# A change to a kernel

A Trainium2 kernel in raw Bass. Each change is traced through the code before it is run; then its result is given, and at the end why.

## The inputs

The reference program's inputs, by name, type and shape:

~~~text
L0_attn_hidden_states: float32 [4, 256, 512]
L0_attn_Wqkv: float32 [512, 544]
L0_attn_Wo: float32 [512, 512]
L0_ffn_qweight_gu: uint32 [64, 2752]
L0_ffn_qzeros_gu: uint32 [4, 344]
L0_ffn_scales_gu: float32 [4, 2752]
L0_ffn_g_idx_gu: int32 [512]
L0_ffn_qweight_down: uint32 [172, 512]
L0_ffn_qzeros_down: uint32 [10, 64]
L0_ffn_scales_down: float32 [10, 512]
L0_ffn_g_idx_down: int32 [1376]
~~~

## The kernel

This version passes the check below. Parts that the changes do not touch are left out, as marked.

~~~python
from contextlib import ExitStack
import numpy as np
import concourse.bass as bass
from concourse import mybir
F32 = mybir.dt.float32
F32R = mybir.dt.float32r
BF16 = mybir.dt.bfloat16
I32 = mybir.dt.int32
U32 = mybir.dt.uint32
ALU = mybir.AluOpType
ACT = mybir.ActivationFunctionType
AX_X = mybir.AxisListType.X
P = 128
EPS = 1e-5
def alibi_slopes(n):
    cp2 = 2 ** int(np.floor(np.log2(n)))
    base = 2.0 ** (-2.0 ** (-(np.log2(cp2) - 3)))
    return [float(np.float32(v)) for v in base ** np.arange(1, n + 1, dtype=np.float64)]
class Steps:
    def __init__(self, eng, sem, base=0):
        self.eng, self.sem, self.base, self.n = eng, sem, base, 0
    def did(self, ins):
        ins.then_inc(self.sem, 1)
        self.n += 1
    def wait(self):
        self.eng.wait_ge(self.sem, self.base + self.n)
def macaron_block(nc, x_in, w_qkv, w_o, qw_gu, qz_gu, sc_gu, gi_gu, qw_d, qz_d, sc_d, gi_d, out):
    B, S, D = x_in.shape
    T = B * S
    HD = (w_qkv.shape[1] - D) // 2
    NH = D // HD
    F = qw_d.shape[0] * 8
    G_GU, G_D = sc_gu.shape[0], sc_d.shape[0]
    TT = T // P
    KT = D // P
    NJ = (F + P - 1) // P
    HALF = 4 * P
    NHALF = T // HALF
    JA = 3
    FA, FB = JA * P, F - JA * P
    NG = NH // 4
    SLOPES = alibi_slopes(NH)
    RC = 2 * F + D
    KC = D + F
    EARLY = 3 * P
    assert (D, HD, S, TT % 4, NHALF) == (512, 16, 2 * P, 0, 2)
    def jw(j):
        return min(P, F - j * P)
    x_tiles = x_in.rearrange("b (t p) d -> (b t) p d", p=P)
    out_tiles = out.rearrange("b (t p) d -> (b t) p d", p=P)
    spill = nc.dram_tensor("gate_up_tail", (P, 2 * KT * 2 * FB), F32, kind="Internal").ap()
    at = [(nc.sbuf_base + 31) // 32 * 32]
    def place(name, shape, dt, size):
        t = nc.alloc_sbuf_tensor_at(name, shape, dt, offset=at[0])
        n = int(np.prod(shape[1:])) * size
        at[0] += (n + 31) // 32 * 32
        return t
    x = place("x", [P, TT, D], F32, 4)
    w_a = place("w_a", [P, 2, KT, 2, FA], F32R, 4)
    w_d = place("w_d", [P, 2, NJ, D], F32R, 4)
    xt_at = at[0]
    xt = place("xt", [P, 2, KT, HALF], F32R, 4)
    xn = place("xn", [P, 2, D], F32, 4)
    ident = place("ident", [P, P], F32, 4)
    dist = place("dist", [P, 3, P], F32, 4)
    pid = place("pid", [P, 4], I32, 4)
    shifts = place("shifts", [P, 1], I32, 4)
    row32 = place("row32", [P, 1], F32, 4)
    headmask = place("headmask", [P, 4], F32, 4)
    hsel = place("hsel", [P, 1], F32, 4)
    stats = place("stats", [P, 4, 6], F32, 4)
    mv = place("mv", [P, TT, 2], F32, 4)
    rstd = place("rstd", [P, TT], F32, 4)
    nwt = place("nwt", [P, 2, 4], F32, 4)
    nmax = place("nmax", [P, 4, 4], F32, 4)
    dq_at = at[0]
    table = place("table", [P, RC], BF16, 2)
    onehot = place("onehot", [P, KC], BF16, 2)
    raw = place("raw", [P, 4, 512], I32, 4)
    wf = place("wf", [P, 2, 512], F32, 4)
    ff_at = at[0] = max(at[0], dq_at + 4 * (KT * (D + 9 * HD) + KT * D + KT * S))
    sil = place("sil", [P, 2, HALF], F32, 4)
    hf = place("hf", [P, 2, HALF], F32, 4)
# ... lines 84 to 94 left out
    at[0] = dq_at
    wqkv = place("wqkv", [P, KT, D + 9 * HD], F32, 4)
    wo = place("wo", [P, KT, D], F32, 4)
    xa = place("xa", [P, KT, S], F32, 4)
    assert at[0] <= ff_at
    at[0] = ff_at
    sc = place("sc", [P, 4, 4 * P], F32, 4)
    at_t = place("at_t", [P, 2, KT, S], F32, 4)
    assert at[0] <= tail_at
    qp = place("qp", [P, 2, NG, S], F32R, 4)
    kp = place("kp", [P, 2, 2, 4, S], F32R, 4)
    vp = place("vp", [P, 2, 2, 4 * (64 + HD)], F32, 4)
    pt = place("pt", [P, 2, 12 * P], F32, 4)
    rden = place("rden", [P, 2, S], F32, 4)
    sums = place("sums", [P, 2, 8], F32, 4)
    inv = place("inv", [P, 2, 8], F32, 4)
    inv16 = place("inv16", [P, 2, 8, HD], F32, 4)
    assert at[0] <= top, (at[0], top)
    assert top <= nc.sbuf_usable_end, (top, nc.sbuf_usable_end)
    ctx = ExitStack()
    with ctx:
        bank = [ctx.enter_context(nc.psum_tensor(f"bank{n}", [P, 512], F32)) for n in range(8)]
        acc = bank[0:4]
        gate_ps, up_ps, z_ps, s_ps = bank[4], bank[5], bank[6], bank[7]
        def sem(name):
            return ctx.enter_context(nc.semaphore(name))
# ... lines 121 to 156 left out
        h_lo = sem("h_lo_ready")
        down_ok = sem("down_done")
        x_upd = sem("x_updated")
        vp_set = sem("v_blocks_set")
        a_xt = sem("attn_xt_ready")
        a_kv = sem("kv_projected")
        a_q = sem("q_projected")
        a_qhi = sem("q_hi_ready")
        a_qlo = sem("q_lo_ready")
        a_khi = sem("k_hi_padded")
        a_klo = sem("k_lo_padded")
        a_vp = sem("v_padded")
        a_s = sem("scores_done")
        a_sb = sem("scores_biased")
        a_max = sem("max_ready")
        a_exp = sem("exp_done")
        a_pt = sem("exp_transposed")
        a_ptc = sem("exp_t_copied")
        a_pv = sem("pv_done")
# ... lines 176 to 183 left out
        NC = 3 * NJ
        LAST = NG * B - 1
        early_gu = slice(0, EARLY)
        strips = vp[:, :, :, :].rearrange("p b k (h n) -> p b k h n", n=64 + HD)
        def tile_no(kind, s, t):
            return {"ffn": 4 * s + t + (8 if s >= 2 else 0), "attn": 8 + 2 * s + t}[kind]
        def chunk(c):
            if c < 2:
                return 0, c
            if c == NC - 1:
                return NJ - 1, 2
            j, kind = divmod(c - 2, 3)
            return (j, 2) if kind == 2 else (j + 1, kind)
        chunk_no = {chunk(c): c for c in range(NC)}
        def w_gu(part, kt, gu, j):
            if j < JA:
                return w_a[:, part, kt, gu, j * P:(j + 1) * P]
            return w_b[:, part, kt, gu, (j - JA) * P:(j - JA) * P + jw(j)]
        def dq_dst(part, c):
            j, kind = chunk(c)
            if kind == 2:
                return w_d[0:jw(j), part, j, :]
            if j < JA:
                return w_a[:, part, 2 * kind:2 * kind + 2, :, j * P:(j + 1) * P]
            return w_b[:, part, 2 * kind:2 * kind + 2, :, (j - JA) * P:(j - JA) * P + jw(j)]
        def chunk_of(buf, c):
            j, kind = chunk(c)
            if kind == 2:
                return buf[0:jw(j), 0:D]
            return buf[:, 0:4 * jw(j)].rearrange("p (k g n) -> p k g n", k=2, g=2)
        def gu_cols(t, cols):
            return t[:, 0:2 * F].rearrange("p (g n) -> p g n", g=2)[:, :, cols]
        @block.sync
        def _(sp):
            def load_raw(c):
                j, kind = chunk(c)
                if c >= 4:
                    sp.wait_ge(dq_mul, c - 3)
                if kind == 2:
                    src = bass.AP(qw_d.tensor, j * (P // 8) * D, [[D, jw(j) // 8], [0, 8], [1, D]])
                    sp.dma_start(raw[0:jw(j), c % 4, :], src).then_inc(raw_in[c % 4], 16)
                    return
                for k in range(2):
                    for g in range(2):
                        row0 = (2 * kind + k) * (P // 8)
                        src = bass.AP(qw_gu.tensor, row0 * 2 * F + g * F + j * P,
                                      [[2 * F, P // 8], [0, 8], [1, jw(j)]])
                        n = (2 * k + g) * jw(j)
                        sp.dma_start(raw[:, c % 4, n:n + jw(j)], src).then_inc(raw_in[c % 4], 16)
            for t in range(4):
                sp.dma_start(x[:, t, :], x_tiles[t]).then_inc(x_in_s[t], 16)
            sp.dma_start(gint[:, D:KC], bass.AP(gi_d.tensor, 0, [[0, P], [1, F]])).then_inc(gi_d_in, 16)
            for c in range(4):
                load_raw(c)
            for t in range(4, TT):
                sp.dma_start(x[:, t, :], x_tiles[t]).then_inc(x_in_s[4], 16)
            for c in range(4, NC):
                load_raw(c)
            sp.wait_ge(w_lo, NC)
            qkv_rows = w_qkv.rearrange("(k p) n -> p k n", p=P)
            sp.dma_start(wqkv[:, :, 0:D], qkv_rows[:, :, 0:D]).then_inc(aw_in, 16)
            sp.dma_start(wqkv[:, :, D + 8 * HD:D + 9 * HD], qkv_rows[:, :, D + HD:D + 2 * HD])\
                .then_inc(aw_in, 16)
            for k in range(KT):
                src = qkv_rows[:, k, D:D + HD].unsqueeze(1).to_broadcast([P, 8, HD])
                sp.dma_start(wqkv[:, k, D:D + 8 * HD].rearrange("p (c n) -> p c n", c=8), src)\
                    .then_inc(aw_in, 16)
            sp.dma_start(wo[:, :, :], w_o.rearrange("(k p) n -> p k n", p=P)).then_inc(aw_in, 16)
            tail = w_b[:, :, :, :, :].bitcast(F32).rearrange("p a k g n -> p (a k g n)")
            sp.dma_start(spill, tail).then_inc(spilled, 16)
            sp.wait_ge(spilled, 16)
            sp.wait_ge(a_pv, LAST + 1)
            sp.wait_ge(a_norm, LAST + 1)
            sp.dma_start(tail, spill).then_inc(refilled, 16)
            sp.wait_ge(refilled, 16)
            for t in range(TT):
                sp.wait_ge(x_upd, TT + t + 1)
                sp.dma_start(out_tiles[t], x[:, t, :]).then_inc(stored, 16)
            sp.wait_ge(stored, 16 * TT)
        @block.gpsimd
        def _(pool):
            st = Steps(pool, pool_step)
            st.did(nc.gpsimd.iota(pid[:, 0:1], [[0, 1]], base=0, channel_multiplier=1))
            nc.gpsimd.memset(zraw[:, :], 0).then_inc(zeroed, 1)
            nc.gpsimd.memset(gu_cols(sraw[0:32, :], slice(EARLY, F)), 0.0).then_inc(zeroed, 1)
            st.did(nc.gpsimd.memset(ident[:, :], 0.0))
            st.did(nc.gpsimd.iota(dist[:, 0, :], [[1, P]], base=0, channel_multiplier=-1,
                                  allow_small_or_imprecise_dtypes=True))
            st.did(nc.gpsimd.iota(dist[:, 1:3, :], [[P, 2], [1, P]], base=-P, channel_multiplier=-1,
                                  allow_small_or_imprecise_dtypes=True))
            st.wait()
            nc.gpsimd.affine_select(out=ident[:, :], in_=ident[:, :], compare_op=ALU.not_equal, fill=1.0,
# ... lines 276 to 298 left out
        def _(act):
            act.wait_ge(zeroed, 1)
            act.dma_start(zraw[96:96 + G_GU, 0:F // 4], qz_gu).then_inc(z_in, 16)
            act.dma_start(zraw[96:96 + G_D, F // 4:RC // 8], qz_d).then_inc(z_in, 16)
            act.dma_start(gint[:, 0:D], bass.AP(gi_gu.tensor, 0, [[0, P], [1, D]])).then_inc(gi_in, 16)
            act.wait_ge(zeroed_a, 2)
            gu3 = sc_gu.rearrange("r (g n) -> r g n", g=2)
            act.dma_start(gu_cols(sraw[0:G_GU, :], early_gu), gu3[:, :, early_gu]).then_inc(sa_in, 16)
            act.dma_start(sraw[0:G_D, 2 * F:RC], sc_d).then_inc(sa_in, 16)
            act.wait_ge(zeroed, 2)
            act.dma_start(gu_cols(sraw[0:G_GU, :], slice(EARLY, F)), gu3[:, :, EARLY:F]).then_inc(sb_in, 16)
            act.wait_ge(z_unpacked, 8)
            nc.scalar.copy(gu_cols(table[96:128, :], early_gu), gu_cols(zint[96:128, :], early_gu))\
                .then_inc(z_tab, 1)
            nc.scalar.copy(table[96:128, 2 * F:RC], zint[96:128, 2 * F:RC]).then_inc(z_tab, 1)
            def xt_high(s, t):
                act.wait_ge(tr_ok, tile_no("ffn", s, t) + 1)
                src = bank[6 + t % 2][:, :].rearrange("p (k n) -> p k n", k=KT)
                nc.scalar.copy(xt[:, 0, :, t * P:(t + 1) * P], src).then_inc(xt_hi, 1)
            def dq_high(c):
                act.wait_ge(dq_mul, c + 1)
                nc.scalar.copy(dq_dst(0, c), chunk_of(wf[:, c % 2, :], c)).then_inc(w_hi, 1)
            def silu(s, j):
                n = NJ * s + j
                act.wait_ge(gate_ok, n + 1)
                if n >= 2:
                    act.wait_ge(h_ok, n - 1)
                nc.scalar.activation(sil[0:jw(j), n % 2, :], gate_ps[0:jw(j), :], ACT.Silu)\
                    .then_inc(sil_ok, 1)
            def h_high(s, j):
                n = NJ * s + j
                act.wait_ge(h_ok, n + 1)
                if n >= 2:
                    act.wait_ge(down_ok, n - 1)
                nc.scalar.copy(hs[0:jw(j), n % 2, 0, :], hf[0:jw(j), n % 2, :]).then_inc(h_hi, 1)
            def x_copy(b):
                for t in range(2):
                    act.wait_ge(tr_ok, tile_no("attn", b, t) + 1)
                    nc.scalar.copy(xa[:, :, t * P:(t + 1) * P],
                                   bank[6 + t][:, :].rearrange("p (k n) -> p k n", k=KT)).then_inc(a_xt, 1)
            def k_high(b):
                act.wait_ge(a_kv, b + 1)
                for h in range(4):
                    nc.scalar.activation(kp[:, b % 2, 0, h, :], bank[6][:, 0:S], ACT.Copy,
                                         scale=headmask[:, h:h + 1]).then_inc(a_khi, 1)
            def q_high(b, i):
                act.wait_ge(a_q, 2 * b + i + 1)
                for g in range(4 * i, 4 * i + 4):
                    src = bank[7 - i][64 * (g % 2):64 * (g % 2) + 64, (g // 2 % 2) * S:(g // 2 % 2 + 1) * S]
                    nc.scalar.activation(qp[0:64, b % 2, g, :], src, ACT.Copy, scale=HD ** -0.5)\
                        .then_inc(a_qhi, 1)
            def scale_rest(r):
                rows = slice(64 - 32 * r, 96 - 32 * r)
                if r == 0:
                    act.wait_ge(sb_in, 16)
                else:
                    act.wait_ge(s_sub, r)
                nc.scalar.copy(gu_cols(table[rows, :], slice(EARLY, F)),
                               gu_cols(sraw[0:32, :], slice(EARLY, F))).then_inc(s_conv, 1)
            for t in range(4):
                xt_high(0, t)
            nc.scalar.copy(gu_cols(table[96:128, :], slice(EARLY, F)),
                           gu_cols(zint[96:128, :], slice(EARLY, F))).then_inc(z_tab, 1)
            scale_rest(0)
            dq_high(0)
# ... lines 364 to 392 left out
            def exps(n):
                act.wait_ge(a_max, n + 1)
                g, u = divmod(n, 3)
                if u == 0 and g >= 2:
                    act.wait_ge(a_inv, g - 1)
                heads, w, first = (4, P, 0) if u == 0 else (2, S, 2 + 2 * u)
                for h in range(heads):
                    r = sc[:, n % 4, h * w:(h + 1) * w]
                    ins = nc.scalar.activation(r, r, ACT.Exp, bias=nmax[:, n % 4, h:h + 1],
                                               accum_out=sums[:, g % 2, first + h:first + h + 1])
                ins.then_inc(a_exp, 1)
            def exp_t(n):
                g, u = divmod(n, 3)
                act.wait_ge(a_pt, n + 1)
                heads = pt[:, g % 2, :].rearrange("p (h n) -> p h n", h=4)
                if u == 0:
                    dst, src = heads[:, :, 0:P], bank[2 + n % 2][:, :].rearrange("p (h n) -> p h n", h=4)
                else:
                    dst = heads[:, 2 * u - 2:2 * u, P:3 * P]
                    src = bank[2 + n % 2][:, :].rearrange("p (h n) -> p h n", h=2)
                nc.scalar.copy(dst, src).then_inc(a_ptc, 1)
            def between(m):
                b, g = divmod(m, NG)
                if b + 1 < B:
                    if g == 1:
                        x_copy(b + 1)
                    if g == 3:
                        k_high(b + 1)
                    if g in (4, 5):
                        q_high(b + 1, g - 4)
                elif g in (4, 5):
                    xt_high(2, 2 * g - 8)
                    xt_high(2, 2 * g - 7)
            def rden_copy(g):
                act.wait_ge(a_pv, g + 1)
                if g >= 2:
                    act.wait_ge(a_norm, g - 1)
                nc.scalar.copy(rden[0:64, g % 2, :], bank[4 + g % 2][0:64, S:2 * S]).then_inc(a_rden, 1)
            for n in range(3):
                exps(n)
# ... lines 433 to 453 left out
        def _(dve):
            st = Steps(dve, dve_step)
            def moments(tiles):
                for t in tiles:
                    st.did(nc.vector.bn_stats(stats[:, t % 4, :], x[:, t, :]))
                st.wait()
                for t in tiles:
                    st.did(nc.vector.bn_aggr(mv[:, t, :], stats[:, t % 4, :]))
            def rstd_seed(half):
                a, u, y = nwt[:, 0, :], nwt[:, 1, :], rstd[:, 4 * half:4 * half + 4]
                st.wait()
                st.did(nc.vector.tensor_scalar(a, mv[:, 4 * half:4 * half + 4, 1], EPS, None, ALU.add))
                st.wait()
                st.did(nc.vector.tensor_scalar(u.bitcast(I32), a.bitcast(I32), 1, None,
                                               ALU.logical_shift_right))
                st.wait()
                st.did(nc.vector.tensor_scalar(y.bitcast(I32), u.bitcast(I32), -1.0, float(0x5f3759df),
                                               ALU.mult, ALU.add))
                st.did(nc.vector.tensor_scalar(a, a, -0.5, None, ALU.mult))
            def rstd_step(half):
                a, u, y = nwt[:, 0, :], nwt[:, 1, :], rstd[:, 4 * half:4 * half + 4]
                st.wait()
                st.did(nc.vector.tensor_tensor(u, y, y, ALU.mult))
                st.wait()
                st.did(nc.vector.tensor_tensor(u, u, a, ALU.mult))
                st.wait()
                st.did(nc.vector.scalar_tensor_tensor(out=y, in0=u, scalar=1.5, in1=y, op0=ALU.add,
                                                      op1=ALU.mult))
            def rstds(half):
                rstd_seed(half)
                for _ in range(3):
                    rstd_step(half)
                st.wait()
            def xn_tile(n, tile):
                if n >= 2:
                    dve.wait_ge(tr_ok, n - 1)
                nc.vector.tensor_scalar(xn[:, n % 2, :], x[:, tile, :], mv[:, tile, 0:1],
                                        rstd[:, tile:tile + 1], ALU.subtract, ALU.mult).then_inc(xn_ok, 1)
            def xt_low(s, t):
                dve.wait_ge(xt_hi, 4 * s + t + 1)
                src = bank[6 + t % 2][:, :].rearrange("p (k n) -> p k n", k=KT)
                nc.vector.tensor_tensor(xt[:, 1, :, t * P:(t + 1) * P], src,
                                        xt[:, 0, :, t * P:(t + 1) * P].bitcast(F32), ALU.subtract)\
                    .then_inc(xt_lo, 1)
            def ffn_xn(s, t):
                xn_tile(tile_no("ffn", s, t), 4 * (s % 2) + t)
            def dequant(c):
                j, kind = chunk(c)
                dve.wait_ge(raw_in[c % 4], sum(16 if chunk(k)[1] == 2 else 64
                                               for k in range(c % 4, c + 1, 4)))
                rows = jw(j) if kind == 2 else P
                flat = raw[0:rows, c % 4, 0:(D if kind == 2 else 4 * jw(j))]
                st.did(nc.vector.tensor_scalar(flat, flat, shifts[0:rows, :], 15,
                                               ALU.logical_shift_right, ALU.bitwise_and))
                if c >= 2:
                    dve.wait_ge(w_lo, c - 1)
# ... lines 510 to 517 left out
            def h_mul(s, j):
                n = NJ * s + j
                dve.wait_ge(up_ok, n + 1)
                dve.wait_ge(sil_ok, n + 1)
                if n >= 2:
                    dve.wait_ge(h_hi, n - 1)
                nc.vector.tensor_tensor(hf[0:jw(j), n % 2, :], sil[0:jw(j), n % 2, :],
                                        up_ps[0:jw(j), :], ALU.mult).then_inc(h_ok, 1)
            def h_low(s, j):
                n = NJ * s + j
                dve.wait_ge(h_hi, n + 1)
                nc.vector.tensor_tensor(hs[0:jw(j), n % 2, 1, :], hf[0:jw(j), n % 2, :],
                                        hs[0:jw(j), n % 2, 0, :].bitcast(F32), ALU.subtract)\
                    .then_inc(h_lo, 1)
            def ffn_out(s, tiles=range(4)):
                dve.wait_ge(down_ok, NJ * (s + 1))
                for t in tiles:
                    r = x[:, 4 * (s % 2) + t, :]
                    nc.vector.scalar_tensor_tensor(out=r, in0=acc[t][:, :], scalar=0.5, in1=r,
                                                   op0=ALU.mult, op1=ALU.add).then_inc(x_upd, 1)
            nc.vector.memset(gu_cols(sraw[0:32, :], early_gu), 0.0).then_inc(zeroed_a, 1)
            nc.vector.memset(sraw[0:32, 2 * F:RC], 0.0).then_inc(zeroed_a, 1)
            dve.wait_ge(pool_step, 1)
            st.did(nc.vector.tensor_scalar(shifts[:, :], pid[:, 0:1], 7, 2, ALU.bitwise_and,
                                           ALU.logical_shift_left))
            st.did(nc.vector.tensor_scalar(pid[:, 1:2], pid[:, 0:1], 31, None, ALU.bitwise_and))
            st.did(nc.vector.tensor_scalar(pid[:, 2:3], pid[:, 0:1], 63, 4, ALU.bitwise_and,
                                           ALU.logical_shift_right))
            st.wait()
            nc.vector.tensor_copy(row32[:, :], pid[:, 1:2]).then_inc(rows_ok, 1)
            st.did(nc.vector.tensor_copy(hsel[:, :], pid[:, 2:3]))
            st.wait()
            for h in range(4):
                st.did(nc.vector.tensor_scalar(headmask[:, h:h + 1], hsel[:, :], float(h), None,
                                               ALU.is_equal))
            for t in range(4):
                dve.wait_ge(x_in_s[t], 16)
                st.did(nc.vector.bn_stats(stats[:, t, :], x[:, t, :]))
            st.wait()
            for t in range(4):
                st.did(nc.vector.bn_aggr(mv[:, t, :], stats[:, t, :]))
            dve.wait_ge(z_in, 32)
            z = zint[96:128, :].rearrange("p (w e) -> p w e", e=8)
            for e in range(8):
                nc.vector.tensor_scalar(z[:, :, e], zraw[96:128, :], 4 * e, 15,
                                        ALU.logical_shift_right, ALU.bitwise_and).then_inc(z_unpacked, 1)
            rstds(0)
            ffn_xn(0, 0)
# ... lines 566 to 580 left out
            for row0 in (64, 32, 0):
                for cols in (lambda t: gu_cols(t, early_gu), lambda t: t[:, 2 * F:RC]):
                    ins = nc.vector.tensor_copy(cols(table[row0:row0 + 32, :]), cols(sraw[0:32, :]))
                    if row0 == 0:
                        ins.then_inc(s_early, 1)
                    else:
                        st.did(ins)
                if row0 > 0:
# ... lines 589 to 597 left out
            def scale_remainder(r):
                dve.wait_ge(s_conv, r + 1)
                rows = slice(64 - 32 * r, 96 - 32 * r)
                cols = gu_cols(sraw[0:32, :], slice(EARLY, F))
                nc.vector.tensor_tensor(cols, cols, gu_cols(table[rows, :], slice(EARLY, F)),
                                        ALU.subtract).then_inc(s_sub, 1)
                dve.wait_ge(s_sub, r + 1)
            scale_remainder(0)
            dve.wait_ge(x_in_s[4], 64)
            for j in range(NJ):
# ... lines 608 to 610 left out
                if j + 1 < NJ:
                    dequant(3 * j + 3)
                else:
                    for t in range(2):
                        xt_low(1, t)
# ... lines 616 to 634 left out
            for j in range(NJ):
# ... lines 636 to 638 left out
                    dve.wait_ge(x_upd, 4)
                    moments(range(4))
                if j == 3:
                    rstds(0)
                    for t in range(2):
                        xn_tile(tile_no("attn", 0, t), t)
            def k_low(b):
                if b == 0:
                    dve.wait_ge(vp_set, 1)
                dve.wait_ge(a_khi, 4 * b + 4)
                for kt in range(2):
                    v4 = bank[6][:, S + kt * HD * 4:S + (kt + 1) * HD * 4].rearrange("p (h n) -> p h n", h=4)
                    nc.vector.tensor_copy(strips[:, b % 2, kt, :, 0:HD], v4).then_inc(a_vp, 1)
                for h in range(4):
                    nc.vector.scalar_tensor_tensor(out=kp[:, b % 2, 1, h, :], in0=bank[6][:, 0:S],
                                                   scalar=headmask[:, h:h + 1],
                                                   in1=kp[:, b % 2, 0, h, :].bitcast(F32),
                                                   op0=ALU.mult, op1=ALU.subtract).then_inc(a_klo, 1)
            def q_low(b, i):
                dve.wait_ge(a_qhi, NG * b + 4 * i + 4)
                for g in range(4 * i, 4 * i + 4):
                    src = bank[7 - i][64 * (g % 2):64 * (g % 2) + 64, (g // 2 % 2) * S:(g // 2 % 2 + 1) * S]
                    nc.vector.scalar_tensor_tensor(out=qp[64:128, b % 2, g, :], in0=src, scalar=HD ** -0.5,
                                                   in1=qp[0:64, b % 2, g, :].bitcast(F32),
                                                   op0=ALU.mult, op1=ALU.subtract).then_inc(a_qlo, 1)
            def attn_out(b, t):
                dve.wait_ge(a_y, 2 * b + t + 1)
                r = x[:, 2 * b + t, :]
                nc.vector.tensor_tensor(r, bank[7 - t][:, :], r, ALU.add).then_inc(a_x, 1)
            k_low(0)
            q_low(0, 0)
            ffn_out(1, range(0, 2))
            def unit(n):
                return (4, P) if n % 3 == 0 else (2, S)
            def biased(n):
                g, u = divmod(n, 3)
# ... lines 675 to 677 left out
                heads, w = unit(n)
                d = dist[:, 0, :] if u == 0 else dist[:, 1:3, :].rearrange("p a b -> p (a b)")
                for h in range(heads):
                    slope = SLOPES[4 * (g % NG) + (h if u == 0 else 2 * u - 2 + h)]
                    ins = nc.vector.scalar_tensor_tensor(
                        out=sc[:, n % 4, h * w:(h + 1) * w], in0=d, scalar=slope,
                        in1=bank[n % 2][:, h * w:(h + 1) * w], op0=ALU.mult, op1=ALU.add)
                ins.then_inc(a_sb, 1)
            def maxima(n):
                heads, w = unit(n)
                dve.wait_ge(a_sb, n + 1)
                nc.vector.tensor_reduce(nmax[:, n % 4, 0:heads],
                                        sc[:, n % 4, :].rearrange("p (h n) -> p h n", h=heads),
                                        AX_X, ALU.max, negate=True).then_inc(a_max, 1)
            def inverses(g):
                dve.wait_ge(a_exp, 3 * g + 3)
                nc.vector.reciprocal(inv[:, g % 2, :], sums[:, g % 2, :]).then_inc(a_inv, 1)
            def inverse_copies(g):
                dve.wait_ge(a_inv, g + 1)
                if g >= 2:
                    dve.wait_ge(a_pv, g - 1)
                nc.vector.tensor_copy(inv16[:, g % 2, :, :],
                                      inv[:, g % 2, :].unsqueeze(2).to_broadcast([P, 8, HD]))\
                    .then_inc(a_inv16, 1)
            def normalise(g):
                o, b = bank[4 + g % 2], g // NG
                dve.wait_ge(a_rden, g + 1)
                r = 64 * (g % 2)
                nc.vector.tensor_tensor(at_t[r:r + 64, b % 2, g % NG // 2, :], o[0:64, 0:S],
                                        rden[0:64, g % 2, :], ALU.mult).then_inc(a_norm, 1)
# ... lines 708 to 720 left out
                        xn_tile(tile_no("attn", b + 2, t), 2 * b + 4 + t)
# ... lines 722 to 752 left out
                xn_tile(tile_no("attn", 1, t), 2 + t)
# ... lines 754 to 796 left out
        def _(pe):
            def transposes(n, ps):
                pe.wait_ge(xn_ok, n + 1)
                for k in range(KT):
                    ins = nc.tensor.transpose(ps[:, k * P:(k + 1) * P], xn[:, n % 2, k * P:(k + 1) * P],
                                              ident[:, :])
                ins.then_inc(tr_ok, 1)
            def ffn_transposes(s, t):
                if t >= 2:
                    pe.wait_ge(xt_lo, 4 * s + t - 1)
                transposes(tile_no("ffn", s, t), bank[6 + t % 2])
            def broadcasts(c):
# ... lines 809 to 816 left out
                for ps, lo, hi in ((z_ps, 96, 128), (s_ps, 0, 96)):
# ... lines 818 to 820 left out
                    else:
                        for k in range(2):
                            kt = 2 * kind + k
                            ins = nc.tensor.matmul(
                                ps[:, 2 * k * jw(j):2 * (k + 1) * jw(j)].rearrange("p (g n) -> p g n", g=2),
                                onehot[lo:hi, kt * P:(kt + 1) * P],
                                gu_cols(table[lo:hi, :], slice(j * P, j * P + jw(j))), start=True, stop=True)
                ins.then_inc(dq_bc, 1)
            PARTS = ((0, 0), (1, 0), (0, 1))
            def gate_up(s, j, gu):
# ... lines 831 to 838 left out
                if n >= 1:
                    pe.wait_ge(*((sil_ok, n) if gu == 0 else (h_ok, n)))
                ps = (gate_ps, up_ps)[gu]
                for k in range(KT):
# ... lines 843 to 845 left out
                    for q, (a, b) in enumerate(PARTS):
                        ins = nc.tensor.matmul(ps[0:jw(j), :], w_gu(a, k, gu, j), xt[:, b, k, :],
                                               start=(k == 0 and q == 0), stop=(k == KT - 1 and q == 2))
                ins.then_inc((gate_ok, up_ok)[gu], 1)
            def down(s, j):
                n = NJ * s + j
                pe.wait_ge(h_hi, n + 1)
                pe.wait_ge(h_lo, n + 1)
                if s == 0:
                    pe.wait_ge(w_hi, chunk_no[j, 2] + 1)
                    pe.wait_ge(w_lo, chunk_no[j, 2] + 1)
                if s in (1, 3) and j == 0:
                    pe.wait_ge(x_upd, 4 * s)
                for t in range(4):
                    for q, (a, b) in enumerate(PARTS):
                        ins = nc.tensor.matmul(acc[t][:, :], hs[0:jw(j), n % 2, a, t * P:(t + 1) * P],
                                               w_d[0:jw(j), b, j, :],
                                               start=(j == 0 and q == 0), stop=(j == NJ - 1 and q == 2))
                ins.then_inc(down_ok, 1)
            def project_k(b):
                pe.wait_ge(a_xt, 2 * b + 2)
                if b == 0:
                    pe.wait_ge(aw_in, 16 * (KT + 3))
                for k in range(KT):
                    nc.tensor.matmul(bank[6][:, 0:S], wqkv[:, k, D:D + 8 * HD], xa[:, k, :], start=(k == 0),
                                     stop=(k == KT - 1))
            def project_v(kt):
                for k in range(KT):
                    v_cols = wqkv[:, k, D + 8 * HD:D + 9 * HD].unsqueeze(1).to_broadcast([P, 4, HD])
                    o = bank[6][:, S + kt * 4 * HD:S + (kt + 1) * 4 * HD].rearrange("p (h n) -> p h n", h=4)
                    ins = nc.tensor.matmul(o, xa[:, k, kt * P:(kt + 1) * P], v_cols,
                                           start=(k == 0), stop=(k == KT - 1))
                if kt == 1:
                    ins.then_inc(a_kv, 1)
            def project_q(b, i, steps):
                if i == 1 and steps[0] == 0:
                    pe.wait_ge(a_klo, 4 * b + 4)
                    pe.wait_ge(a_vp, 2 * b + 2)
                for n in steps:
                    m, k = divmod(n, KT)
                    ins = nc.tensor.matmul(bank[7 - i][:, m * S:(m + 1) * S],
                                           wqkv[:, k, (2 * i + m) * P:(2 * i + m + 1) * P], xa[:, k, :],
                                           start=(k == 0), stop=(k == KT - 1))
                if steps[-1] == 2 * KT - 1:
                    ins.then_inc(a_q, 1)
            def scores(n):
                g, u = divmod(n, 3)
                b = g // NG
                if n < 2:
                    pe.wait_ge(x_upd, 4 + n + 1)
                else:
                    pe.wait_ge(a_sb, n - 1)
                if u == 0:
                    pe.wait_ge(a_qlo, g + 1)
                    if g % NG == 0:
                        pe.wait_ge(a_klo, 4 * b + 4)
                for part in range(2):
                    if u == 0:
                        q, k = qp[:, b % 2, g % NG, 0:P], kp[:, b % 2, part, :, 0:P]
                    else:
                        q, k = qp[:, b % 2, g % NG, P:S], kp[:, b % 2, part, 2 * u - 2:2 * u, :]
                    ins = nc.tensor.matmul(bank[n % 2][:, :].rearrange("p (h n) -> p h n", h=k.shape[1]),
                                           q, k, start=(part == 0), stop=(part == 1))
                ins.then_inc(a_s, 1)
            def exp_transposes(n):
                pe.wait_ge(a_exp, n + 1)
                if n >= 2:
                    pe.wait_ge(a_ptc, n - 1)
                for i in range(4):
                    ins = nc.tensor.transpose(bank[2 + n % 2][:, i * P:(i + 1) * P],
                                              sc[:, n % 4, i * P:(i + 1) * P], ident[:, :])
                ins.then_inc(a_pt, 1)
            def weighted_values(g, heads):
                b = g // NG
                if heads[0] == 0:
                    if g % NG == 0:
                        pe.wait_ge(a_vp, 2 * b + 2)
                    if g >= 2:
                        pe.wait_ge(a_norm, g - 1)
                pe.wait_ge(a_ptc, 3 * g + (3 if heads[-1] >= 2 else 2))
                o = bank[4 + g % 2]
                for h in heads:
                    e = 3 * P * h
                    nc.tensor.matmul(o[0:64, 0:S], vp[:, b % 2, 0, h * 64:(h + 1) * 64], pt[:, g % 2, e:e + S],
                                     start=(h == 0), stop=False, skip_group_check=True)
                    nc.tensor.matmul(o[0:64, P:S], vp[:, b % 2, 1, h * 64:(h + 1) * 64],
                                           pt[:, g % 2, e + S:e + S + P], start=False, stop=(h == 3),
                                           skip_group_check=True)
                if heads[-1] == 3:
                    pe.wait_ge(a_inv16, g + 1)
                    for t in range(2):
                        src = inv16[:, g % 2, 4 * t:4 * t + 4, :].rearrange("p h n -> p (h n)")
                        ins = nc.tensor.transpose(o[0:64, S + t * P:S + (t + 1) * P], src, ident[:, :])
                    ins.then_inc(a_pv, 1)
            def project_out(b, t, steps):
                pe.wait_ge(a_norm, NG * (b + 1))
                for k in steps:
                    ins = nc.tensor.matmul(bank[7 - t][:, :], at_t[:, b % 2, k, t * P:(t + 1) * P],
                                           wo[:, k, :], start=(k == 0), stop=(k == KT - 1))
                if steps[-1] == KT - 1:
                    ins.then_inc(a_y, 1)
            def extra(m, u):
                b, g = divmod(m, NG)
                if b + 1 < B:
                    if g == 0 and u >= 1:
                        if u == 1:
                            pe.wait_ge(a_qlo, NG * (b + 1))
                            if b >= 2:
                                pe.wait_ge(a_x, 2 * (b - 1))
                        transposes(tile_no("attn", b + 1, u - 1), bank[5 + u])
                    if g == 2 and u == 0:
                        project_k(b + 1)
                    if g == 2 and u >= 1:
                        project_v(u - 1)
                    if g in (3, 4):
                        project_q(b + 1, g - 3, (range(0, 2), range(2, 5), range(5, 8))[u])
                elif g in (3, 4) and u >= 1:
                    if g == 3:
                        pe.wait_ge(a_x, 2 * (b - 1))
                    ffn_transposes(2, 2 * (g - 3) + u - 1)
                g0 = 5 if b + 1 < B else 6
                if b >= 1 and g in (g0, g0 + 1):
                    if u == 0:
                        if b + 1 < B:
                            pe.wait_ge(a_qlo, NG * (b + 1) + 4 * (g - 4))
                        else:
                            pe.wait_ge(xt_lo, 12)
                    project_out(b - 1, g - g0, (range(0, 1), range(1, 2), range(2, 4))[u])
            pe.wait_ge(consts, 1)
            for t in range(2):
                ffn_transposes(0, t)
            for t in range(2, 4):
                ffn_transposes(0, t)
            pe.wait_ge(s_early, 2)
            pe.wait_ge(z_tab, 2)
# ... lines 981 to 984 left out
            for j in range(NJ):
# ... lines 986 to 990 left out
                if j + 1 < NJ:
                    broadcasts(3 * j + 4)
                else:
                    pe.wait_ge(dq_mul, NC)
                    ffn_transposes(1, 0)
                    ffn_transposes(1, 1)
                if j >= 1:
                    down(0, j - 1)
            ffn_transposes(1, 2)
            ffn_transposes(1, 3)
            down(0, NJ - 1)
            for j in range(NJ):
                gate_up(1, j, 0)
                if j == 5:
                    for t in range(2):
                        transposes(tile_no("attn", 0, t), bank[6 + t])
                gate_up(1, j, 1)
                if j == NJ - 1:
                    project_k(0)
                    project_v(0)
                    project_v(1)
                    project_q(0, 0, range(2 * KT))
                if j >= 1:
                    down(1, j - 1)
            down(1, NJ - 1)
            pe.wait_ge(consts, 3)
            for n in range(3):
                scores(n)
                if n == 1:
                    project_q(0, 1, range(2 * KT))
            for m in range(LAST + 1):
                for u in range(3):
                    if m < LAST:
                        scores(3 * m + 3 + u)
                    exp_transposes(3 * m + u)
                    if m >= 1:
                        weighted_values(m - 1, (range(0, 2), range(2, 3), range(3, 4))[u])
                    extra(m, u)
            weighted_values(LAST, range(4))
# ... lines 1030 to 1034 left out
            for j in range(1, NJ):
                gate_up(2, j, 0)
                gate_up(2, j, 1)
                if j == NJ - 1:
                    pe.wait_ge(a_x, TT)
                    ffn_transposes(3, 0)
                    ffn_transposes(3, 1)
                down(2, j - 1)
            ffn_transposes(3, 2)
            ffn_transposes(3, 3)
            down(2, NJ - 1)
            for j in range(NJ):
# ... lines 1047 to 1051 left out
_INS = ["L0_attn_hidden_states", "L0_attn_Wqkv", "L0_attn_Wo", "L0_ffn_qweight_gu", "L0_ffn_qzeros_gu",
        "L0_ffn_scales_gu", "L0_ffn_g_idx_gu", "L0_ffn_qweight_down", "L0_ffn_qzeros_down",
        "L0_ffn_scales_down", "L0_ffn_g_idx_down"]
def kernel(**inputs):
# ... lines 1056 to 1059 left out
    for name in _INS:
# ... lines 1061 to 1064 left out
        args.append(nc.dram_tensor(f"in_{name}", a.shape, mybir.dt.from_np(a.dtype), kind="ExternalInput").ap())
    shape = inputs["L0_attn_hidden_states"].shape
    out = nc.dram_tensor("out", shape, F32, kind="ExternalOutput").ap()
# ... lines 1068 to 1071 left out
~~~

## The check

Each version is built for the chip and then run in the instruction-level simulator with its race detector on. The run must end, and the outputs must be finite and agree with the reference within bounds. A version can fail by a data race, a semaphore race, a deadlock, NaN or inf, wrong values, a read of memory that it has not written, or a refusal by the build. The simulator fills memory that was never written with NaN and refuses most reads of bytes that still belong to an earlier tile.

## Change 1, to the kernel above

~~~diff
--- before.py
+++ after.py
@@ -66,7 +66,7 @@
     pid = place("pid", [P, 4], I32, 4)
     shifts = place("shifts", [P, 1], I32, 4)
     row32 = place("row32", [P, 1], F32, 4)
-    headmask = place("headmask", [P, 4], F32, 4)
+    headmask = place("headmask", [P, 2], F32, 4)
     hsel = place("hsel", [P, 1], F32, 4)
     stats = place("stats", [P, 4, 6], F32, 4)
     mv = place("mv", [P, TT, 2], F32, 4)
@@ -101,8 +101,8 @@
     sc = place("sc", [P, 4, 4 * P], F32, 4)
     at_t = place("at_t", [P, 2, KT, S], F32, 4)
     assert at[0] <= tail_at
-    qp = place("qp", [P, 2, NG, S], F32R, 4)
-    kp = place("kp", [P, 2, 2, 4, S], F32R, 4)
+    qp = place("qp", [P, 2, NH // 2, S], F32R, 4)
+    kp = place("kp", [P, 2, 2, S], F32R, 4)
     vp = place("vp", [P, 2, 2, 4 * (64 + HD)], F32, 4)
     pt = place("pt", [P, 2, 12 * P], F32, 4)
     rden = place("rden", [P, 2, S], F32, 4)
@@ -163,6 +163,7 @@
         a_q = sem("q_projected")
         a_qhi = sem("q_hi_ready")
         a_qlo = sem("q_lo_ready")
+        a_qdup = sem("q_rows_repeated")
         a_khi = sem("k_hi_padded")
         a_klo = sem("k_lo_padded")
         a_vp = sem("v_padded")
@@ -195,6 +196,8 @@
             j, kind = divmod(c - 2, 3)
             return (j, 2) if kind == 2 else (j + 1, kind)
         chunk_no = {chunk(c): c for c in range(NC)}
+        def q_splits(b, i):
+            return 4 * (2 * b + i + 1)
         def w_gu(part, kt, gu, j):
             if j < JA:
                 return w_a[:, part, kt, gu, j * P:(j + 1) * P]
@@ -252,6 +255,11 @@
             tail = w_b[:, :, :, :, :].bitcast(F32).rearrange("p a k g n -> p (a k g n)")
             sp.dma_start(spill, tail).then_inc(spilled, 16)
             sp.wait_ge(spilled, 16)
+            for b in range(B):
+                for i in range(2):
+                    sp.wait_ge(a_qlo, q_splits(b, i))
+                    rows = qp[:, b % 2, 8 * i:8 * i + 8, :].bitcast(F32)
+                    sp.dma_start(rows[64:128], rows[0:64]).then_inc(a_qdup, 16)
             sp.wait_ge(a_pv, LAST + 1)
             sp.wait_ge(a_norm, LAST + 1)
             sp.dma_start(tail, spill).then_inc(refilled, 16)
@@ -338,15 +346,15 @@
                                    bank[6 + t][:, :].rearrange("p (k n) -> p k n", k=KT)).then_inc(a_xt, 1)
             def k_high(b):
                 act.wait_ge(a_kv, b + 1)
-                for h in range(4):
-                    nc.scalar.activation(kp[:, b % 2, 0, h, :], bank[6][:, 0:S], ACT.Copy,
-                                         scale=headmask[:, h:h + 1]).then_inc(a_khi, 1)
+                for h in range(2):
+                    nc.scalar.activation(kp[0:64, b % 2, h, :], bank[6][0:64, 0:S], ACT.Copy,
+                                         scale=headmask[0:64, h:h + 1]).then_inc(a_khi, 1)
             def q_high(b, i):
                 act.wait_ge(a_q, 2 * b + i + 1)
-                for g in range(4 * i, 4 * i + 4):
-                    src = bank[7 - i][64 * (g % 2):64 * (g % 2) + 64, (g // 2 % 2) * S:(g // 2 % 2 + 1) * S]
-                    nc.scalar.activation(qp[0:64, b % 2, g, :], src, ACT.Copy, scale=HD ** -0.5)\
-                        .then_inc(a_qhi, 1)
+                for n in range(4):
+                    src = bank[7 - i][32 * n:32 * n + 32, :].rearrange("p (m s) -> p m s", m=2)
+                    nc.scalar.activation(qp[0:32, b % 2, 8 * i + n:8 * i + 8:4, :], src, ACT.Copy,
+                                         scale=HD ** -0.5).then_inc(a_qhi, 1)
             def scale_rest(r):
                 rows = slice(64 - 32 * r, 96 - 32 * r)
                 if r == 0:
@@ -541,13 +549,13 @@
             st.did(nc.vector.tensor_scalar(shifts[:, :], pid[:, 0:1], 7, 2, ALU.bitwise_and,
                                            ALU.logical_shift_left))
             st.did(nc.vector.tensor_scalar(pid[:, 1:2], pid[:, 0:1], 31, None, ALU.bitwise_and))
-            st.did(nc.vector.tensor_scalar(pid[:, 2:3], pid[:, 0:1], 63, 4, ALU.bitwise_and,
+            st.did(nc.vector.tensor_scalar(pid[:, 2:3], pid[:, 0:1], 31, 4, ALU.bitwise_and,
                                            ALU.logical_shift_right))
             st.wait()
             nc.vector.tensor_copy(row32[:, :], pid[:, 1:2]).then_inc(rows_ok, 1)
             st.did(nc.vector.tensor_copy(hsel[:, :], pid[:, 2:3]))
             st.wait()
-            for h in range(4):
+            for h in range(2):
                 st.did(nc.vector.tensor_scalar(headmask[:, h:h + 1], hsel[:, :], float(h), None,
                                                ALU.is_equal))
             for t in range(4):
@@ -645,21 +653,22 @@
             def k_low(b):
                 if b == 0:
                     dve.wait_ge(vp_set, 1)
-                dve.wait_ge(a_khi, 4 * b + 4)
+                dve.wait_ge(a_khi, 2 * b + 2)
                 for kt in range(2):
                     v4 = bank[6][:, S + kt * HD * 4:S + (kt + 1) * HD * 4].rearrange("p (h n) -> p h n", h=4)
                     nc.vector.tensor_copy(strips[:, b % 2, kt, :, 0:HD], v4).then_inc(a_vp, 1)
-                for h in range(4):
-                    nc.vector.scalar_tensor_tensor(out=kp[:, b % 2, 1, h, :], in0=bank[6][:, 0:S],
-                                                   scalar=headmask[:, h:h + 1],
-                                                   in1=kp[:, b % 2, 0, h, :].bitcast(F32),
+                for h in range(2):
+                    nc.vector.scalar_tensor_tensor(out=kp[64:128, b % 2, h, :], in0=bank[6][64:128, 0:S],
+                                                   scalar=headmask[64:128, h:h + 1],
+                                                   in1=kp[0:64, b % 2, h, :].bitcast(F32),
                                                    op0=ALU.mult, op1=ALU.subtract).then_inc(a_klo, 1)
             def q_low(b, i):
-                dve.wait_ge(a_qhi, NG * b + 4 * i + 4)
-                for g in range(4 * i, 4 * i + 4):
-                    src = bank[7 - i][64 * (g % 2):64 * (g % 2) + 64, (g // 2 % 2) * S:(g // 2 % 2 + 1) * S]
-                    nc.vector.scalar_tensor_tensor(out=qp[64:128, b % 2, g, :], in0=src, scalar=HD ** -0.5,
-                                                   in1=qp[0:64, b % 2, g, :].bitcast(F32),
+                dve.wait_ge(a_qhi, q_splits(b, i))
+                for n in range(4):
+                    src = bank[7 - i][32 * n:32 * n + 32, :].rearrange("p (m s) -> p m s", m=2)
+                    pairs = slice(8 * i + n, 8 * i + 8, 4)
+                    nc.vector.scalar_tensor_tensor(out=qp[32:64, b % 2, pairs, :], in0=src, scalar=HD ** -0.5,
+                                                   in1=qp[0:32, b % 2, pairs, :].bitcast(F32),
                                                    op0=ALU.mult, op1=ALU.subtract).then_inc(a_qlo, 1)
             def attn_out(b, t):
                 dve.wait_ge(a_y, 2 * b + t + 1)
@@ -879,7 +888,7 @@
                     ins.then_inc(a_kv, 1)
             def project_q(b, i, steps):
                 if i == 1 and steps[0] == 0:
-                    pe.wait_ge(a_klo, 4 * b + 4)
+                    pe.wait_ge(a_klo, 2 * b + 2)
                     pe.wait_ge(a_vp, 2 * b + 2)
                 for n in steps:
                     m, k = divmod(n, KT)
@@ -895,17 +904,21 @@
                     pe.wait_ge(x_upd, 4 + n + 1)
                 else:
                     pe.wait_ge(a_sb, n - 1)
+                if u == 0 and g % 4 == 0:
+                    pe.wait_ge(a_qdup, 16 * (g // 4 + 1))
+                    if g % NG == 0:
+                        pe.wait_ge(a_qlo, q_splits(b, 0))
+                        pe.wait_ge(a_klo, 2 * b + 2)
+                pair = 2 * (g % NG)
                 if u == 0:
-                    pe.wait_ge(a_qlo, g + 1)
-                    if g % NG == 0:
-                        pe.wait_ge(a_klo, 4 * b + 4)
-                for part in range(2):
-                    if u == 0:
-                        q, k = qp[:, b % 2, g % NG, 0:P], kp[:, b % 2, part, :, 0:P]
-                    else:
-                        q, k = qp[:, b % 2, g % NG, P:S], kp[:, b % 2, part, 2 * u - 2:2 * u, :]
-                    ins = nc.tensor.matmul(bank[n % 2][:, :].rearrange("p (h n) -> p h n", h=k.shape[1]),
-                                           q, k, start=(part == 0), stop=(part == 1))
+                    for n2 in range(2):
+                        ins = nc.tensor.matmul(
+                            bank[n % 2][:, n2 * S:(n2 + 1) * S].rearrange("p (h n) -> p h n", h=2),
+                            qp[:, b % 2, pair + n2, 0:P], kp[:, b % 2, :, 0:P], start=True, stop=True)
+                else:
+                    ins = nc.tensor.matmul(bank[n % 2][:, :].rearrange("p (h n) -> p h n", h=2),
+                                           qp[:, b % 2, pair + u - 1, P:S], kp[:, b % 2, :, :],
+                                           start=True, stop=True)
                 ins.then_inc(a_s, 1)
             def exp_transposes(n):
                 pe.wait_ge(a_exp, n + 1)
@@ -947,27 +960,31 @@
             def extra(m, u):
                 b, g = divmod(m, NG)
                 if b + 1 < B:
-                    if g == 0 and u >= 1:
-                        if u == 1:
-                            pe.wait_ge(a_qlo, NG * (b + 1))
+                    for t in {1: range(0, 1), 2: range(1, 2)}[u] if g == 0 and u >= 1 and b >= 1 \
+                            else range(2) if g == 0 and u == 2 else ():
+                        if t == 0:
+                            pe.wait_ge(a_qlo, q_splits(b, 1))
                             if b >= 2:
                                 pe.wait_ge(a_x, 2 * (b - 1))
-                        transposes(tile_no("attn", b + 1, u - 1), bank[5 + u])
+                        transposes(tile_no("attn", b + 1, t), bank[6 + t])
                     if g == 2 and u == 0:
                         project_k(b + 1)
                     if g == 2 and u >= 1:
                         project_v(u - 1)
                     if g in (3, 4):
                         project_q(b + 1, g - 3, (range(0, 2), range(2, 5), range(5, 8))[u])
-                elif g in (3, 4) and u >= 1:
-                    if g == 3:
+                elif g == 3 and u >= 1:
+                    if u == 1:
                         pe.wait_ge(a_x, 2 * (b - 1))
-                    ffn_transposes(2, 2 * (g - 3) + u - 1)
+                    ffn_transposes(2, u - 1)
+                elif g == 4 and u == 2:
+                    ffn_transposes(2, 2)
+                    ffn_transposes(2, 3)
                 g0 = 5 if b + 1 < B else 6
                 if b >= 1 and g in (g0, g0 + 1):
                     if u == 0:
                         if b + 1 < B:
-                            pe.wait_ge(a_qlo, NG * (b + 1) + 4 * (g - 4))
+                            pe.wait_ge(a_qlo, q_splits(b + 1, g - 5))
                         else:
                             pe.wait_ge(xt_lo, 12)
                     project_out(b - 1, g - g0, (range(0, 1), range(1, 2), range(2, 4))[u])
@@ -1014,10 +1031,9 @@
                     down(1, j - 1)
             down(1, NJ - 1)
             pe.wait_ge(consts, 3)
+            project_q(0, 1, range(2 * KT))
             for n in range(3):
                 scores(n)
-                if n == 1:
-                    project_q(0, 1, range(2 * KT))
             for m in range(LAST + 1):
                 for u in range(3):
                     if m < LAST:
~~~

### Trace

1. The hunks, in order.
   - `headmask` goes from [P,4] to [P,2].
   - `qp` becomes [P,2,16,S]. `kp` becomes [P,2,2,S].
   - Semaphore `a_qdup` and the count `q_splits(b, i)` are added.
   - SP gains eight DMAs that copy `qp` rows 0:64 to rows 64:128.
   - `k_high` writes `kp[0:64]`, two increments. `q_high` writes `qp[0:32]`, four increments.
   - The mask bits become (p & 31) >> 4, with two columns.
   - `k_low` writes `kp[64:128]`, two increments. `q_low` writes `qp[32:64]`, four increments.
   - `project_q` waits `a_klo` 2b+2.
   - `scores` uses one matmul per pair and new waits.
   - `extra` moves transposes and rewrites waits.
   - `project_q(0, 1)` moves before `scores(0)`.

2. Space. `headmask` takes one 32-byte unit before and after. `qp` was 2·8·256·4 = 16384 B and is 2·16·256·4 = 32768 B. `kp` was 2·2·4·256·4 = 16384 B and is 2·2·256·4 = 4096 B. The net is +4096 B. `top` and `tail_at` are set in unprinted lines, so the total cannot be formed. The later asserts stay unresolved here.

3. Does the head algebra hold? `bank[7-i]` has 128 rows, eight heads, for each m. Rows 32n..32n+31 are one pair of heads, pair (2i+m)·4+n. For i=0, n=1 the slice `8*i+n:8*i+8:4` is 1, 5, which matches m=0, 1. For i=1, n=3 it is 11, 15, which also matches. The contraction then has q-high, q-low, q-high, q-low against k-high, k-high, k-low, k-low, in blocks of 32 rows. The mask (p & 31) >> 4 selects 16 rows in each block. K is broadcast eight times over 128 rows, so rows 64:128 of `bank[6]` equal rows 0:64, and the remainder pairs with the right high part. The values are right.

4. `scores` output, u=0: n2=0 writes columns 0:256 for heads 0 and 1, n2=1 writes 256:512 for heads 2 and 3. The second `start=True` clears written-bits of the bank but not data, as the Trainium skill's PSUM page states, and nothing accumulates. For u=1, 2 the pair is 2g+u-1, heads 2u-2 and 2u-1. This agrees with the slope index in `biased`.

5. Operands of `q_high` and `q_low`. In `q_low`, n=3: in0 is PSUM rows 96:128, in1 is `qp[0:32]` in SBUF, the scalar is the immediate `HD ** -0.5`, and out is `qp[32:64]`. There is only one SBUF input, so no two SBUF starts can differ. Starts 0, 32, 64 and 96 with 32 rows stay in their quadrants.

6. Operands of `k_low`: `in0=bank[6][64:128, 0:S]`, `scalar=headmask[64:128, h:h + 1]`, `in1=kp[0:64, b % 2, h, :].bitcast(F32)`, out `kp[64:128, ...]`. Are the SBUF inputs aligned? in0 is PSUM. The pointer scalar is SBUF and starts at partition 64. in1 is SBUF and starts at partition 0. The Trainium skill's VectorE page says that the compiler back end compares the start partitions of the SBUF inputs of a `scalar_tensor_tensor`, pointer scalar included, and refuses the instruction with NCC_IBIR297 when they differ. Its exception is a pointer scalar in PSUM; `headmask` comes from `place`, so it is in SBUF. The old form used the full 128 rows of both, both starting at 0. The new form has 64 against 0 on each of its eight instances (B = 4, two h). Nothing in the code makes the two starts equal. This meets the refusal.

7. `k_high`: `kp[0:64]`, `bank[6][0:64]` and `headmask[0:64]` all start at 0, so it is clean.

8. The copy DMA. SP waits `a_qlo` at 4, 8, 12 and so on. Each `q_low` call gives 4 and itself waits `a_qhi` at the same count, so both halves of rows 0:64 are written before each copy. Source and destination partitions are disjoint, and dim 0 alone steps partitions. The write follows `spilled` >= 16, so it does not hit the spill read. It is legal.

9. Can `a_qdup` be met by mixed increments? DMA (0,0) is issued at `a_qlo` 4 and DMA (0,1) at `a_qlo` 8, with no wait on `a_qdup` between them. `scores(0)` waits `a_qdup` 16. `project_q(0, 1)` is now issued before `scores(0)`, so `q_high` and `q_low` for (0,1) may run before that wait is met, subject to the partly unprinted ACT and DVE order. The skill's DMA page warns that two DMAs in flight on one semaphore can fill a count before the first has landed. SP does not hold DMA (0,1) for DMA (0,0) to land. A semaphore race is thus possible at the wait for 16, and likewise for later values: 48 at g=8 with (1,0) and (1,1). This fault belongs to the run, not to the build.

10. Do the counts admit a hang? `project_q(0,1)` needs `a_klo` 2 and `a_vp` 2, both supplied by `k_low(0)` before `q_low(0, 0)`. `scores(0)` needs `a_qdup` 16, `a_qlo` 4 and `a_klo` 2, and no score is needed to produce them in the printed DVE lines. At g=4 `a_qdup` 32 needs (0,1); where its halves stand among the ACT and DVE steps is unprinted. At g=31, the last, no new wait occurs; g=28 waits 128, which is eight DMAs. The totals match.

11. Reuse of `qp`. `q_high(b+2, ...)` follows `project_q(b+2)` on PE, which is issued after the scores of b and waits chained through `a_qlo`. The copy of b must have landed before the scores of b pass, apart from the mixed count in step 9. The removed `a_qlo` g+1 wait is replaced by the copy wait at each multiple of four groups, which covers eight pairs.

12. `extra`. For b=0, g=0 both transposes come at u=2, t=0 first with wait `a_qlo` 8. For b>=1, u=1 does t=0 and u=2 does t=1. The `ffn_transposes(2, ...)` calls still cover t=0..3 in order. `q_splits(b+1, g-5)` gives 8b+12 at g=5, the old value 8(b+1)+4, and one call's worth more at g=6, as before. These close.

13. Weighing. The certain fault is step 6: two SBUF inputs of one `scalar_tensor_tensor` start at partitions 64 and 0, independent of schedule and found before any run. The possible fault is step 9, a shared DMA semaphore, which only a run would show. The space total and the unprinted lines remain unknown. The forecast is that the build refuses the kernel, with a semaphore race next should it be accepted.

Verdict before the run: the build refuses it (chance of passing: 8 in 100).

### Result

The version failed with a semaphore race.

~~~text
SemaphoreRace: PE (I-4837) waits for semaphore $152 q_rows_repeated >= 48, which can be met by SP (I-247) (incremented it to 48) and also by SP (I-249) (incremented it to 64): on hardware the wait may pass after either.
~~~

## Trying a fix

Step 9 found this fault. `q_rows_repeated` is `a_qdup`: PE waits for 48 at g = 8, SP I-247 is likely copy (1,0), reaching 48, and I-249 copy (1,1), reaching 64. A repair must make each copy land before SP issues the next.

~~~diff
--- before.py
+++ after.py
@@ -261,4 +261,5 @@
                     rows = qp[:, b % 2, 8 * i:8 * i + 8, :].bitcast(F32)
                     sp.dma_start(rows[64:128], rows[0:64]).then_inc(a_qdup, 16)
+                    sp.wait_ge(a_qdup, 16 * (2 * b + i + 1))
             sp.wait_ge(a_pv, LAST + 1)
             sp.wait_ge(a_norm, LAST + 1)
~~~

Copy (1,1) is now issued after `a_qdup` has reached 48, so its increments come after all that PE's wait counts; the same holds for every other copy. The new waits run from 16 to 128 and depend only on copies already issued, so they add no cycle, and no space changes. A second fault may still be hidden, such as a race in the left-out order of the DVE steps. Chance of passing: 85 in 100.

The patched version passed the check.

The run confirms that holding SP after each copy removes the race and starts no hang; the patched version was not run on a chip. It cures the fault but gives up the overlap between the two copies of each later b; from one b to the next, PE's waits for 32, 64 and 96 already kept the copies apart. "A repair must make each copy land before SP issues the next" is too strong: holding copies (1,1), (2,1) and (3,1) behind the copy before them covers 48, 80 and 112, and a semaphore per half would also do for them.

## Why change 1 failed

The rule comes from the Trainium skill's DMA page: when two DMAs in flight share a semaphore, a count can be filled by the later one, and stale partitions were seen so on trn2. Where the increments are those of DMAs that share one semaphore, as here, one that a wait did not count is safe only when ordered after that wait or after the increments it counted.

At g = 8 neither held. PE waits in `scores(24)`, issued at m = 7, and has finished `project_q(1, 1)` at m = 4. The waits for 80 and 112 are exposed alike. Those for 32, 64 and 96 are not, because the next `project_q` follows them in PE order.

Before the change no DMA took part: `q_low` wrote rows 64:128 of `qp` itself, and its increments of `a_qlo` came from one engine in order. A chip could be harmed, since nothing guaranteed that the copied rows had landed when they were read (not run).

The trace in hindsight. Step 9 found the fault, with the very value 48, but step 13 put it second. Step 6 went wrong: it took `scalar=headmask[64:128, h:h + 1]` beside `in1=kp[0:64, b % 2, h, :].bitcast(F32)` as a certain refusal by the check's build. The skill's VectorE page does say the compiler back end refuses such start partitions; the check's build did not, since this version reached the race detector, and the patched version passed with both operands kept. By that page's model of hangs the instruction is not the dangerous kind, since its other tensor, `in0=bank[6][64:128, 0:S]`, is in PSUM.

Step 9 also left the race as merely possible and said "likewise for later values". Following PE order shows that only the waits for the first half of each later b are exposed. Whether the wait for 16 is exposed depends on the left-out placing of the (0,1) steps; the message does not name it.

To carry over. When a change adds a run of DMAs that increment one semaphore, check for each consumer wait whether the next DMA can be issued before that wait is met and before the DMAs it counts have landed; if so, the count does not say which DMA has landed.
